# A change to a kernel

A Trainium2 kernel in Tile. Each change is traced through the code before it is run; then its result is given, and at the end why.

## The inputs

From the reference program:

~~~python
kernel_name = 'mk_prb_d1_jaxref_r4_ecfbfb'
def setup_inputs(seed: int=0):
    np.random.seed(seed)
    _w = jnp.asarray
    def _L0_attn_setup():
        import jax, jax.numpy as jnp
        import numpy as np
        DIM = 512
        HIDDEN = 704
        EPS = 1e-05
        key = jax.random.key(seed)
        ks = jax.random.split(key, 8)
        B, T = (4, 512)
        x = jax.random.normal(ks[0], (B, T, DIM), dtype=jnp.float32)
        Wk = jax.random.normal(ks[1], (HIDDEN, DIM), dtype=jnp.float32) / np.sqrt(DIM)
        Wr = jax.random.normal(ks[2], (HIDDEN, DIM), dtype=jnp.float32) / np.sqrt(DIM)
        Wv = jax.random.normal(ks[3], (DIM, HIDDEN), dtype=jnp.float32) / np.sqrt(HIDDEN)
        time_mix_k = jnp.ones((DIM,), dtype=jnp.float32)
        time_mix_r = jnp.ones((DIM,), dtype=jnp.float32)
        time_decay = jax.random.uniform(ks[4], (HIDDEN,), dtype=jnp.float32, minval=-0.1, maxval=-0.01)
        ln_gamma = jnp.ones((DIM,), dtype=jnp.float32)
        ln_beta = jnp.zeros((DIM,), dtype=jnp.float32)
        return {'x': x, 'time_mix_k': time_mix_k, 'time_mix_r': time_mix_r, 'Wk': Wk, 'Wr': Wr, 'Wv': Wv, 'time_decay': time_decay, 'ln_gamma': ln_gamma, 'ln_beta': ln_beta}
    _L0_attn_in = _L0_attn_setup()
    def _L0_ffn_setup():
        import jax, jax.numpy as jnp
        import numpy as np
        key = jax.random.key(seed)
        k1, k2, k3, k4, k5 = jax.random.split(key, 5)
        B, L, H, N = (2, 512, 512, 2048)
        x = jax.random.normal(k1, (B, L, H), dtype=jnp.float32)
        W0 = jax.random.normal(k2, (N, H), dtype=jnp.float32) * (1.0 / np.sqrt(H))
        bias0 = jax.random.normal(k3, (N,), dtype=jnp.float32) * 0.02
        W1 = jax.random.normal(k4, (H, N), dtype=jnp.float32) * (1.0 / np.sqrt(N))
        bias1 = jax.random.normal(k5, (H,), dtype=jnp.float32) * 0.02
        return {'x': x, 'W0': W0, 'bias0': bias0, 'W1': W1, 'bias1': bias1}
    _L0_ffn_in = _L0_ffn_setup()
    _d = {'L0_attn_x': _L0_attn_in['x'], 'L0_attn_time_mix_k': _L0_attn_in['time_mix_k'], 'L0_attn_time_mix_r': _L0_attn_in['time_mix_r'], 'L0_attn_Wk': _L0_attn_in['Wk'], 'L0_attn_Wr': _L0_attn_in['Wr'], 'L0_attn_Wv': _L0_attn_in['Wv'], 'L0_attn_time_decay': _L0_attn_in['time_decay'], 'L0_attn_ln_gamma': _L0_attn_in['ln_gamma'], 'L0_attn_ln_beta': _L0_attn_in['ln_beta'], 'L0_ffn_W0': _L0_ffn_in['W0'], 'L0_ffn_bias0': _L0_ffn_in['bias0'], 'L0_ffn_W1': _L0_ffn_in['W1'], 'L0_ffn_bias1': _L0_ffn_in['bias1']}
    _x0 = _d['L0_attn_x']
    _d['L0_attn_x'] = jax.random.normal(jax.random.fold_in(jax.random.key(seed), 1), (4, 1024, 512), dtype=_x0.dtype)
    del _x0
    return _d
~~~

## The kernel

This version passes the check below.

~~~python
from collections import defaultdict
from contextlib import ExitStack
from functools import partial
import concourse.bass as bass
import concourse.tile as tile
from concourse import mybir
from concourse.masks import make_identity
from concourse._compat import with_exitstack
F16 = mybir.dt.float16
F32 = mybir.dt.float32
F32R = mybir.dt.float32r
I32 = mybir.dt.int32
AF = mybir.ActivationFunctionType
ALU = mybir.AluOpType
P = 128
EPS = 1e-5
@with_exitstack
def time_mix_and_gelu_ffn(
    ctx: ExitStack,
    tc: tile.TileContext,
    x: bass.AP,
    mix_k: bass.AP,
    mix_r: bass.AP,
    wkT: bass.AP,
    wrT: bass.AP,
    wvT: bass.AP,
    decay: bass.AP,
    gamma: bass.AP,
    beta: bass.AP,
    w0T: bass.AP,
    bias0: bass.AP,
    w1T: bass.AP,
    bias1: bass.AP,
    out: bass.AP,
):
    nc = tc.nc
    B, T, C = x.shape
    HID = wkT.shape[1]
    N = w0T.shape[1]
    TB = 512
    NS = TB // P
    NC = C // P
    NN = N // P
    Q = 32
    S = 4096.0
    MASK = -4096
    NF = HID // P
    H0 = NF * P
    HF = P // 2
    assert HID - H0 == HF and TB == C
    blocks = [(b, t) for b in range(B) for t in range(0, T, TB)]
    LAST = len(blocks) - 1
    def pool(name, bufs, **kw):
        return ctx.enter_context(tc.tile_pool(name=name, bufs=bufs, **kw))
    wide = pool("wide", 1)
    const = pool("const", 1)
    ps_mm = pool("ps_mm", 4, space=bass.MemoryType.PSUM)
    ps_e = pool("ps_e", 4, space=bass.MemoryType.PSUM)
    dram = pool("dram", 1, space=bass.MemoryType.DRAM)
    def part(name, dtype=F32R, tag="q", bufs=48):
        return wide.tile([P, TB], dtype, tag=tag, name=name, bufs=bufs)
    def temp(name):
        return const.tile([P, TB], F32, tag="s", name=name, bufs=5)
    def small(shape, tag, name, bufs=2):
        return const.tile(shape, F32, tag=tag, name=name, bufs=bufs)
    def bank(name):
        return ps_mm.tile([P, TB], F32, tag="mm", name=name)
    def tokens_of(i, s):
        b, t0 = blocks[i]
        return b, slice(t0 + s * P, t0 + (s + 1) * P)
    def load_x(i, name, amid=lambda: None):
        xs = const.tile([P, NS, C], F32, tag="x", name=f"{name}_{i}")
        for s in range(NS):
            if s == NS // 2:
                amid()
            b, rows = tokens_of(i, s)
            nc.sync.dma_start(xs[:, s, :], x[b, rows, :])
        return xs
    FIRST = 3
    sources = (wkT, wrT)
    raw_w = {}
    def load_raw(kind, h):
        w = part(f"w{'kr'[kind]}_{h}", F32)
        raw_w[kind, h] = w.rearrange("p (c k) -> p c k", c=NC)
        src = sources[kind].rearrange("(c p) k -> p c k", p=P)
        nc.sync.dma_start(raw_w[kind, h], src[:, :, h * P : (h + 1) * P])
    x_now = load_x(0, "x", lambda: [load_raw(0, h) for h in range(FIRST)])
    ident = part("ident", F32)[:, :P]
    make_identity(nc, ident)
    nhalf = const.tile([P, NS], F32, name="nhalf")
    nc.vector.memset(nhalf, -0.5)
    eps_sb = const.tile([P, 1], F32, name="eps_sb")
    nc.vector.memset(eps_sb, EPS)
    mix_rows = part("mix_rows", F32)[: 2 * NC, :P]
    mix_sb = const.tile([P, 2 * NC], F32, name="mix_sb")
    rest_sb = const.tile([P, 2 * NC], F32, name="rest_sb")
    mk_sb, mr_sb = mix_sb[:, :NC], mix_sb[:, NC:]
    ND = NF + 1
    late_rows = part("late_rows", F32)[: ND + NN, :P]
    nc.vector.memset(late_rows[:, HF:], 0.0)
    late_sb = const.tile([P, ND + NN], F32, name="late_sb")
    w_sb, b0_sb = late_sb[:, :ND], late_sb[:, ND:]
    def rows_of(ap):
        return ap.rearrange("(c p) -> c p", p=P)
    nc.scalar.dma_start(mix_rows[:NC], rows_of(mix_k))
    nc.scalar.dma_start(mix_rows[NC:], rows_of(mix_r))
    nc.scalar.dma_start(late_rows[:NF], rows_of(decay[:H0]))
    nc.scalar.dma_start(late_rows[NF:ND, :HF], decay[H0:].rearrange("(c p) -> c p", p=HF))
    nc.scalar.dma_start(late_rows[ND:], rows_of(bias0))
    for h in range(FIRST, NF):
        load_raw(0, h)
    for h in range(NF):
        load_raw(1, h)
    raw_half = part("raw_half", F32).rearrange("p (two c k) -> p two c k", two=2, c=NC)
    for kind, src in enumerate(sources):
        nc.sync.dma_start(
            raw_half[:, kind], src.rearrange("(c p) k -> p c k", p=P)[:, :, H0:]
        )
    wv_sb = const.tile([P, NF + 1, C], F32, name="wv_sb")
    gamma_sb = const.tile([P, C], F32, name="gamma_sb")
    beta_sb = const.tile([P, C], F32, name="beta_sb")
    b1_sb = const.tile([P, C], F32, name="b1_sb")
    def load_late_constants():
        for h in range(NF):
            nc.sync.dma_start(wv_sb[:, h, :], wvT[h * P : (h + 1) * P, :])
        for half in range(2):
            nc.sync.dma_start(wv_sb[half * HF : (half + 1) * HF, NF, :], wvT[H0:, :])
        nc.sync.dma_start(gamma_sb, gamma.partition_broadcast(P))
        nc.sync.dma_start(beta_sb, beta.partition_broadcast(P))
        nc.sync.dma_start(b1_sb, bias1.partition_broadcast(P))
    def split(hi, lo, raw):
        nc.scalar.copy(hi, raw)
        nc.vector.tensor_sub(lo, raw, hi.bitcast(F32))
    G = TB // P
    w0 = {}
    w0_raw = {}
    def load_w0(g, c, **home):
        w0_raw[c, g] = raw = part(f"w0raw_{g}_{c}", F32, **home)
        nc.sync.dma_start(raw, w0T[c * P : (c + 1) * P, g * TB : (g + 1) * TB])
    def split_w0(g, c):
        w0[c, g] = part(f"w0h_{c}_{g}"), part(f"w0l_{c}_{g}")
        split(*w0[c, g], w0_raw.pop((c, g)))
    w1_dram = [dram.tile([P, 2, C], F32R, name=f"w1d_{n}") for n in range(NN)]
    w1_raw = {}
    stores = []
    def store_weights():
        while stores:
            nc.sync.dma_start(*stores.pop(0))
    def load_w1_raw(n):
        w1_raw[n] = part(f"w1raw_{n}", F32)
        nc.sync.dma_start(w1_raw[n], w1T[n * P : (n + 1) * P, :])
    def load_w1(i, n):
        if i == LAST and n >= NN - 2:
            parts = [part(f"w1_{i}_{n}_{p}") for p in range(2)]
            for p in range(2):
                nc.sync.dma_start(parts[p].bitcast(F32), w1_dram[n][:, p, :].bitcast(F32))
            return parts
        w1 = wide.tile([P, 2, C], F32R, tag="w1", name=f"w1_{i}_{n}", bufs=2)
        if i == 0:
            split(w1[:, 0, :], w1[:, 1, :], w1_raw.pop(n))
            stores.append((w1_dram[n].bitcast(F32), w1.bitcast(F32)))
        else:
            nc.sync.dma_start(w1.bitcast(F32), w1_dram[n].bitcast(F32))
        return [w1[:, p, :] for p in range(2)]
    kr_dram = {
        (kind, h): [dram.tile([P, TB], F32R, name=f"krd_{kind}_{h}_{p}") for p in range(3)]
        for kind in range(2)
        for h in range(NF)
    }
    half_w = [part(f"half_w_{kind}", tag="half", bufs=2) for kind in range(2)]
    half_w = [w.rearrange("p (c two k) -> p c two k", c=NC, two=2) for w in half_w]
    def truncated(raw, name):
        u = temp(name)
        nc.vector.tensor_scalar(u.bitcast(I32), raw.bitcast(I32), MASK, None, ALU.bitwise_and)
        return u
    def split_kr(kind, h):
        raw = raw_w.pop((kind, h)).rearrange("p c k -> p (c k)")
        name = f"{kind}_{h}"
        u = truncated(raw, f"wu_{name}")
        d = temp(f"wd_{name}")
        nc.vector.tensor_sub(d, raw, u)
        terms = [part(f"wt_{name}_{p}", tag="kr", bufs=6) for p in range(3)]
        nc.scalar.copy(terms[0], u)
        nc.scalar.activation(terms[1], d, AF.Copy, scale=S)
        nc.vector.scalar_tensor_tensor(terms[2], d, -S, u, ALU.mult, ALU.add)
        for p in range(3):
            stores.append((kr_dram[kind, h][p].bitcast(F32), terms[p].bitcast(F32)))
    def split_half():
        u = truncated(raw_half.rearrange("p two c k -> p (two c k)"), "half_u")
        u = u.rearrange("p (two c k) -> p two c k", two=2, c=NC)
        for kind in range(2):
            nc.scalar.copy(half_w[kind][:, :, 0, :], u[:, kind])
            nc.vector.tensor_sub(half_w[kind][:, :, 1, :], raw_half[:, kind], u[:, kind])
    def load_kr(j, kind, h):
        terms = [part(f"kr_{j}_{kind}_{h}_{p}", tag="kr", bufs=6) for p in range(3)]
        for p in range(3):
            nc.sync.dma_start(terms[p].bitcast(F32), kr_dram[kind, h][p].bitcast(F32))
        return [t.rearrange("p (c k) -> p c k", c=NC) for t in terms]
    def split_x(raw, name):
        u = truncated(raw, f"u{name}")
        h, l, m = (part(f"{p}{name}") for p in "hlm")
        nc.scalar.copy(h, u)
        nc.vector.tensor_sub(l, raw, u)
        nc.vector.scalar_tensor_tensor(m, l.bitcast(F32), -S, u, ALU.mult, ALU.add)
        return h, l, m
    xnT = const.tile([P, NC, TB + 1], F32, name="xnT")
    last = const.tile([P, NC, 1], F32, name="last")
    carry = const.tile([P, NF + 1], F32, name="carry")
    def rstd_of(var, name):
        n = var.shape[1]
        r = small([P, n], f"rstd{n}", name)
        nc.gpsimd.tensor_scalar_add(r, var, EPS)
        nc.gpsimd.tensor_tensor(r, r, nhalf[:, :n], ALU.pow)
        return r
    def stats_of(mv, s, src, name):
        st6 = small([P, 6], "st6", name)
        nc.vector.bn_stats(st6, src)
        nc.vector.bn_aggr(mv[:, s, :], st6)
    def normalize(dst, src, mean, rstd):
        nc.vector.tensor_scalar(dst, src, mean, rstd, ALU.subtract, ALU.mult)
    norm = {}
    def norm_stats(i, xs):
        mv = small([P, NS, 2], "mv", f"mvx_{i}")
        for s in range(NS):
            stats_of(mv, s, xs[:, s, :], f"stx_{i}_{s}")
        norm[i] = mv, rstd_of(mv[:, :, 1], f"rx_{i}")
    def norm_apply(i, xs):
        mv, rstd = norm.pop(i)
        for s in range(NS):
            normalize(xs[:, s, :], xs[:, s, :], mv[:, s, 0:1], rstd[:, s : s + 1])
    def transposed(xn, first=0, end=(P // Q) ** 2):
        src = xn.rearrange("p s (c i a) -> p s c i a", c=NC, a=Q)
        dst = xnT[:, :, 1:].rearrange("p c (s j b) -> p s c j b", s=NS, b=Q)
        for k in range(first, end):
            j, i = divmod(k, P // Q)
            nc.vector.transpose(
                dst[i * Q : (i + 1) * Q, :, :, j, :],
                src[j * Q : (j + 1) * Q, :, :, i, :],
            )
    x16s, xks, xrs = {}, {}, {}
    def mixed(i, c):
        t0 = blocks[i][1]
        now = xnT[:, c, 1:]
        if t0 > 0:
            nc.gpsimd.tensor_copy(xnT[:, c, 0:1], last[:, c, :])
        else:
            nc.vector.tensor_copy(xnT[:, c, 0:1], now[:, 0:2][:, 1:2])
        x16s[i, c] = const.tile([P, TB], F16, tag="x16", name=f"x16_{i}_{c}", bufs=4)
        nc.scalar.copy(x16s[i, c], now)
        if t0 + TB < T:
            nc.gpsimd.tensor_copy(last[:, c, :], xnT[:, c, TB : TB + 1])
        xx = temp(f"xx_{i}_{c}")
        nc.vector.tensor_sub(xx, xnT[:, c, :TB], now)
        if i == 1:
            dsts = part(f"xk_{i}_{c}", F32), part(f"xr_{i}_{c}", F32)
        else:
            dsts = temp(f"xk_{i}_{c}"), now
        for dst, m in zip(dsts, (mk_sb, mr_sb)):
            nc.vector.scalar_tensor_tensor(
                dst, xx, m[:, c : c + 1], now, ALU.mult, ALU.add
            )
        xks[i, c] = dsts[0] if i == 1 else split_x(dsts[0], f"k_{i}_{c}")
        xrs[i, c] = dsts[1]
    def split_xr(i, c):
        xrs[i, c] = split_x(xrs[i, c], f"r_{i}_{c}")
    def ffn_input(i):
        xf = [part(f"xf_{i}_{c}", tag="xf", bufs=4) for c in range(NC)]
        for c in range(NC):
            nc.scalar.copy(xf[c], x16s.pop((i, c)))
        return xf
    def product(dst, w, src, c):
        return nc.tensor.matmul(dst, w[:, c, :], src, start=(c == 0), stop=(c == NC - 1))
    def first_inputs(xs, behind):
        pts = [ps_e.tile([P, TB], F32, tag="pe", name=f"pt_0_{c}") for c in range(NC)]
        idle = bank("idle")
        tiny = bank("small")
        mix_t, late_t = tiny[:, : 2 * NC], tiny[:, 2 * NC : 2 * NC + ND + NN]
        mv = small([P, NS, 2], "mv", "mvx_0")
        dev = small([P, NS], f"rstd{NS}", "rx_0")
        rstds = {}
        for c in range(NC):
            xks[0, c] = part(f"xk_0_{c}", F32)
            xrs[0, c] = part(f"xr_0_{c}", F32)
        zeros = nc.const_aps.tensor(0.0, (P, P), F32)
        def busy(n):
            for _ in range(n):
                nc.tensor.matmul(idle[:, :P], zeros, zeros, start=True, stop=True)
        def stats(s):
            stats_of(mv, s, xs[:, s, :], f"stx_0_{s}")
            rstds[s] = rstd_of(mv[:, s, 1:], f"rx_0_{s}")
        def first_stats():
            sixes = [small([P, 6], "st6", f"stx_0_{s}") for s in range(2)]
            rstds[0] = dev[:, :1]
            nc.vector.bn_stats(sixes[0], xs[:, 0, :])
            nc.vector.bn_aggr(mv[:, 0, :], sixes[0])
            nc.scalar.activation(rstds[0], mv[:, 0, 1:], AF.Sqrt, bias=eps_sb)
            nc.vector.bn_stats(sixes[1], xs[:, 1, :])
            nc.vector.reciprocal(rstds[0], rstds[0])
            normalized(0, slice(0, P))
            normalized(0, slice(P, C))
            nc.vector.bn_aggr(mv[:, 1, :], sixes[1])
            rstds[1] = rstd_of(mv[:, 1, 1:], "rx_0_1")
        def normalized(s, cols=slice(0, C)):
            normalize(xs[:, s, cols], xs[:, s, cols], mv[:, s, 0:1], rstds[s])
        def turned(s):
            for c in range(NC):
                nc.tensor.transpose(
                    pts[c][:, s * P : (s + 1) * P], xs[:, s, c * P : (c + 1) * P], ident
                )
        def mixed_first(kind, c, a, b):
            src = pts[c]
            dst = (xks, xrs)[kind][0, c]
            scaled_x = dst if kind == 0 else temp(f"ar_0_{c}")
            j = kind * NC + c
            m = mix_sb[:, j : j + 1]
            scaled = nc.scalar.activation(
                scaled_x[:, a:b], src[:, a:b], AF.Identity, scale=rest_sb[:, j : j + 1]
            )
            def add(a, b, before):
                return nc.vector.scalar_tensor_tensor(
                    dst[:, a:b], src[:, before], m, scaled_x[:, a:b], ALU.mult, ALU.add
                )
            if a == 0:
                add(0, 1, slice(1, 2))
                a = 1
            return scaled, add(a, b, slice(a - 1, b - 1))
        def products(c, cols):
            for h, pk in enumerate(pks):
                product(pk[:, cols], raw_w[0, h], xks[0, c][:, cols], c)
        with tc.manual_schedule(
            engines={nc.scalar.engine, nc.vector.engine, nc.tensor.engine}
        ):
            nc.scalar.activation(dev[:, 1:2], eps_sb, AF.Sqrt)
            busy(10)
            nc.tensor.transpose(mix_t, mix_rows, ident[: 2 * NC, : 2 * NC])
            first_stats()
            nc.scalar.copy(mix_sb, mix_t)
            nc.scalar.activation(rest_sb, mix_t, AF.Identity, bias=1.0, scale=-1.0)
            turned(0)
            nc.tensor.transpose(late_t, late_rows, ident[: ND + NN, : ND + NN])
            busy(1)
            pks = [bank(f"pk_0_{h}") for h in range(FIRST)]
            for s in range(NS):
                cols = slice(s * P, (s + 1) * P)
                for c in range(NC):
                    if c == NC // 2 and s + 1 < NS:
                        normalized(s + 1)
                    mixed_first(0, c, cols.start, cols.stop)
                for c in range(NC):
                    if c == NC - 1 and s + 1 < NS:
                        turned(s + 1)
                    products(c, cols)
                if s == 0:
                    nc.scalar.copy(late_sb, late_t)
                    nc.scalar.activation(w_sb, w_sb, AF.Exp)
                    nc.scalar.activation(w_sb, w_sb, AF.Exp, scale=-1.0)
                if s + 2 < NS:
                    stats(s + 2)
            for c in range(NC):
                scaled, added = mixed_first(1, c, 0, TB)
        behind.enter_context(tc.issue_after(scaled.ins))
        behind.enter_context(tc.issue_after(added.ins))
        def first_x16s():
            for c, pt in enumerate(pts):
                x16s[0, c] = const.tile([P, TB], F16, tag="x16", name=f"x16_0_{c}", bufs=4)
                nc.scalar.copy(x16s[0, c], pt)
                nc.scalar.copy(last[:, c, :], pt[:, TB - 1 :])
        return first_x16s, pks
    gs, ghs, ks = {}, {}, {}
    def scanned(j, h, hw, dst, src):
        t0 = blocks[j][1]
        nc.vector.tensor_tensor_scan(
            dst[:hw],
            w_sb[:hw, h : h + 1].to_broadcast([hw, TB]),
            src[:hw],
            0.0 if t0 == 0 else carry[:hw, h : h + 1],
            ALU.mult,
            ALU.add,
        )
        if t0 + TB < T:
            nc.gpsimd.tensor_copy(carry[:hw, h : h + 1], dst[:hw, TB - 1 : TB])
    def state_tile(j, h):
        gs[j, h] = const.tile([P, TB], F32, tag="g", name=f"g_{j}_{h}", bufs=NF)
        return gs[j, h]
    def gated_half(j, st, r):
        def tokens(ap, odd):
            return ap.rearrange("p (s two t) -> p s two t", two=2, t=P)[:, :, odd, :]
        ghs[j] = const.tile([P, NS // 2, P], F32, tag="gh", name=f"gh_{j}")
        for odd in range(2):
            nc.vector.tensor_mul(
                ghs[j][odd * HF : (odd + 1) * HF], tokens(st[:HF], odd), tokens(r, odd)
            )
    def raw_k(j, h, pk=None):
        if pk is None:
            pk = bank(f"pk_{j}_{h}")
            for c in range(NC):
                product(pk, raw_w[0, h], xks[j, c], c)
        def after():
            rk = temp(f"rk_{j}_{h}")
            nc.scalar.activation(rk, pk, AF.Relu)
            scanned(j, h, P, state_tile(j, h), rk)
        return after
    def raw_r(j, h):
        pr = bank(f"pr_{j}_{h}")
        for c in range(NC):
            state["pr"] = product(pr, raw_w[1, h], xrs[j, c], c)
        def after():
            nc.vector.tensor_mul(gs[j, h], gs[j, h], pr)
        return after
    def raw_halves(j, sums):
        for c in range(NC):
            for q, sum_ in enumerate(sums):
                rows = slice(q * HF, (q + 1) * HF)
                for out_, kind, src in (
                    (sum_[:HF], 0, xks[j, c]),
                    (sum_[HF:], 1, xrs[j, c]),
                ):
                    nc.tensor.matmul(
                        out_,
                        raw_half[rows, kind, c, :],
                        src[rows],
                        start=(c == 0),
                        stop=(c == NC - 1),
                    )
        def after():
            both = temp(f"kr_{j}")
            nc.scalar.copy(both, sums[0])
            nc.vector.tensor_add(both, both, sums[1])
            rk, st = temp(f"rk_{j}_{NF}"), temp(f"st_{j}_{NF}")
            nc.scalar.activation(rk[:HF], both[:HF], AF.Relu)
            scanned(j, NF, HF, st, rk)
            gated_half(j, st, both[HF:])
        return after
    def three_pass(j, kind, h):
        xs = xks if kind == 0 else xrs
        w = ks.pop((j, kind, h))
        pa, pb = bank(f"pa_{j}_{kind}_{h}"), bank(f"pb_{j}_{kind}_{h}")
        for c in range(NC):
            for p in range(2):
                nc.tensor.matmul(
                    pa,
                    w[p][:, c, :],
                    xs[j, c][p],
                    start=(c == 0 and p == 0),
                    stop=(c == NC - 1 and p == 1),
                )
        for c in range(NC):
            product(pb, w[2], xs[j, c][2], c)
        def after():
            a, y = temp(f"a_{j}_{kind}_{h}"), temp(f"y_{j}_{kind}_{h}")
            nc.scalar.activation(a, pa, AF.Copy, scale=1.0 + 1.0 / S)
            nc.vector.scalar_tensor_tensor(y, pb, -1.0 / S, a, ALU.mult, ALU.add)
            if kind == 0:
                nc.scalar.activation(y, y, AF.Relu)
                scanned(j, h, P, state_tile(j, h), y)
            else:
                nc.vector.tensor_mul(gs[j, h], gs[j, h], y)
        return after
    def half_pass(j, kind):
        xs = xks if kind == 0 else xrs
        w = half_w[kind]
        pa = bank(f"ph_{j}_{kind}")
        for c in range(NC):
            for p in range(2):
                nc.tensor.matmul(
                    pa,
                    w[:, c].rearrange("p two k -> p (two k)"),
                    xs[j, c][p],
                    start=(c == 0 and p == 0),
                    stop=(c == NC - 1 and p == 1),
                )
        def after():
            a, y = temp(f"a_{j}_{kind}_{NF}"), temp(f"y_{j}_{kind}_{NF}")
            nc.scalar.copy(a[:HF], pa[HF:])
            nc.vector.tensor_add(y[:HF], pa[:HF], a[:HF])
            if kind == 0:
                nc.scalar.activation(y[:HF], y[:HF], AF.Relu)
                ks[j] = temp(f"st_{j}_{NF}")
                scanned(j, NF, HF, ks[j], y)
            else:
                gated_half(j, ks.pop(j), y[:HF])
        return after
    pos, zs, xres = {}, {}, {}
    def out_full(i, s):
        pos[s] = bank(f"po_{i}_{s}")
        for h in range(NF):
            nc.tensor.matmul(
                pos[s],
                gs[i, h][:, s * P : (s + 1) * P],
                wv_sb[:, h, :],
                start=(h == 0),
                stop=False,
            )
    def out_halves(i, pair):
        for s in pair:
            rows = slice(s % 2 * HF, (s % 2 + 1) * HF)
            for t in range(0, P, HF):
                nc.tensor.matmul(
                    pos[s][t : t + HF],
                    ghs[i][rows, s // 2, t : t + HF],
                    wv_sb[rows, NF, :],
                    start=False,
                    stop=True,
                )
    def residual(i, s):
        po = pos.pop(s)
        mv = small([P, 1, 2], "mv1", f"mvy_{i}_{s}", 4)
        stats_of(mv, 0, po, f"sty_{i}_{s}")
        rstd = rstd_of(mv[:, :, 1], f"ry_{i}_{s}")
        z = const.tile([P, C], F32, tag="z", name=f"z_{i}_{s}", bufs=NS)
        nc.vector.scalar_tensor_tensor(
            z, po, mv[:, 0, 0:1], gamma_sb, ALU.subtract, ALU.mult
        )
        zs[i, s] = z
        def rest():
            nc.vector.scalar_tensor_tensor(z, z, rstd, beta_sb, ALU.mult, ALU.add)
            nc.vector.tensor_add(z, z, xres[i][:, s, :])
        return rest
    def out_piece(i, s):
        out_full(i, s)
        if s % 2 == 0:
            return lambda: None
        pair = (s - 1, s)
        out_halves(i, pair)
        def after():
            rests = [residual(i, s) for s in pair]
            for rest in rests:
                rest()
        return after
    def rounded(i, s, sum_, cols=slice(0, C), base=None):
        e16 = const.tile([P, C], F16, tag="e16", name=f"e16_{i}_{s}_{cols.start}", bufs=4)
        e16 = e16[:, : cols.stop - cols.start]
        nc.vector.tensor_add(e16, sum_, (b1_sb if base is None else base)[:, cols])
        return e16
    def finish(i, s, e16, cols=slice(0, C), stores=1):
        z = zs[i, s]
        b, rows = tokens_of(i, s)
        nc.vector.tensor_add(z[:, cols], z[:, cols], e16)
        width = (cols.stop - cols.start) // stores
        for c0 in range(cols.start, cols.stop, width):
            cut = slice(c0, c0 + width)
            nc.sync.dma_start(out[b, rows, cut], z[:, cut])
    def up(i, n):
        pd = bank(f"pd_{i}_{n}")
        g, k = divmod(n, G)
        for c in range(NC):
            for p in range(2):
                nc.tensor.matmul(
                    pd,
                    w0[c, g][p][:, k * P : (k + 1) * P],
                    xf[c],
                    start=(c == 0 and p == 0),
                    stop=(c == NC - 1 and p == 1),
                )
        def after():
            d16 = const.tile([P, TB], F16, tag="d16", name=f"d16_{i}_{n}")
            nc.scalar.activation(d16, pd, AF.Gelu, bias=b0_sb[:, n : n + 1])
            if i == LAST and n >= NN - 2:
                d = part(f"d_{i}_{n}")
            else:
                d = part(f"d_{i}_{n}", tag="d", bufs=3)
            nc.scalar.copy(d, d16)
            return d
        return after
    def down(n, s, d, w1, first=0, end=NN, sum_=None, cols=slice(0, C)):
        for p in range(2):
            nc.tensor.matmul(
                pe[s] if sum_ is None else sum_,
                d[:, s * P : (s + 1) * P],
                w1[p][:, cols],
                start=(n == first and p == 0),
                stop=(n == end - 1 and p == 1),
            )
    def end_by_columns(s, chunks, base):
        first = NN - len(chunks)
        for half in range(2):
            cols = slice(half * C // 2, (half + 1) * C // 2)
            sum_ = bank(f"end_{s}_{half}")[:, : C // 2]
            for n, operands in chunks:
                down(n, s, *operands, first=first, sum_=sum_, cols=cols)
            finish(LAST, s, rounded(LAST, s, sum_, cols, base), cols)
    AHEAD = 2
    state = {}
    behind = ExitStack()
    first_x16s, pks = first_inputs(x_now, behind)
    for h in range(NF):
        raw_k(0, h, pks[h] if h < FIRST else None)()
        raw_r(0, h)()
    first_x16s()
    xf = ffn_input(0)
    with tc.issue_after(state["pr"].ins):
        sums = [ps_e.tile([P, TB], F32, tag="pe", name=f"pkr_0_{q}") for q in range(2)]
        raw_halves(0, sums)()
    for g in range(2):
        for c in range(NC):
            load_w0(g, c)
            split_w0(g, c)
    for n in range(AHEAD):
        load_w1_raw(n)
    load_late_constants()
    x_now = load_x(1, "x")
    waiting = [(up(0, n)(), load_w1(0, n)) for n in range(AHEAD)]
    norm_stats(1, x_now)
    norm_apply(1, x_now)
    transposed(x_now)
    for c in range(NC):
        load_w0(2, c)
        split_w0(2, c)
    behind.close()
    for n in range(AHEAD, AHEAD + 2):
        load_w1_raw(n)
    followers = []
    e16s = []
    with tc.manual_schedule(engines={nc.tensor.engine, nc.sync.engine}):
        for i in range(len(blocks)):
            j, j2 = i + 1, i + 2
            tail = 4 if i == LAST else 0
            by_columns = range(NS // 2, NS) if tail else ()
            pieces, bg, pre = {}, defaultdict(list), defaultdict(list)
            def put(n, fn, *args):
                bg[n].append(lambda: fn(*args))
            if i == 0:
                def first_res():
                    xres[0] = load_x(0, "xres")
                put(0, first_res)
            for s in range(NS):
                pieces[s] = [out_piece, i, s]
            if j <= LAST:
                if i == 0:
                    order = [(0, h) for h in range(NF)] + [(1, h) for h in range(NF)]
                    for k, (kind, h) in enumerate(order):
                        pieces[4 + k + kind] = [(raw_k, raw_r)[kind], j, h]
                        put(5 + k, split_kr, kind, h)
                    pieces[9] = [
                        lambda j: raw_halves(j, [bank(f"pkr_{j}_{q}") for q in range(2)]), j
                    ]
                    put(13, split_half)
                    for c in range(NC):
                        put(c, mixed, j, c)
                        put(4 + c, partial(load_w0, tag="kr", bufs=6), 3, c)
                        put(6 + c, split_w0, 3, c)
                else:
                    order = [(0, h) for h in range(NF)] + [(1, h) for h in range(NF)]
                    for k, (kind, h) in enumerate(order):
                        pieces[4 + k + 2 * kind] = [three_pass, j, kind, h]
                        def fetch(kind, h):
                            ks[j, kind, h] = load_kr(j, kind, h)
                        put((2, 3)[k] if k < 2 else 2 + k + 2 * (k > 6), fetch, kind, h)
                    pieces[9] = [half_pass, j, 0]
                    pieces[10] = [half_pass, j, 1]
                    for c in range(1, NC):
                        put(c - 1, mixed, j, c)
                    put(4, split_xr, j, 0)
                    put(8, split_xr, j, 1)
                    put(9, split_xr, j, 2)
                    put(9, split_xr, j, 3)
            if j2 <= LAST:
                def fetch_x():
                    state["x"] = load_x(j2, "x")
                put(5, fetch_x)
                put(6, lambda: norm_stats(j2, state["x"]))
                put(7, lambda: norm_apply(j2, state["x"]))
                for n, ks_ in enumerate((0, 5, 10, 16)[:-1]):
                    end = (5, 10, 16)[n]
                    put((8 if i == 0 else 10) + n, lambda a, b: transposed(state["x"], a, b), ks_, end)
                put(13, mixed, j2, 0)
            if j <= LAST:
                def fetch_res():
                    xres[j] = load_x(j, "xres")
                put(14, fetch_res)
            pe = [ps_e.tile([P, C], F32, tag="pe", name=f"pe_{i}_{s}") for s in range(NS)]
            for n in range(NN):
                ahead = n + AHEAD
                if ahead == NN and j <= LAST:
                    xf = ffn_input(j)
                nxt = (i, ahead) if ahead < NN else (j, ahead - NN)
                gelu = up(*nxt) if nxt[0] <= LAST else None
                for follow in followers:
                    follow()
                followers = []
                if gelu:
                    d = gelu()
                if n == 0:
                    for s, e16 in enumerate(e16s):
                        finish(i - 1, s, e16)
                    e16s = []
                if n < NN - tail:
                    operands = waiting.pop(0)
                    for s in range(NS):
                        down(n, s, *operands, end=NN - tail if s in by_columns else NN)
                if gelu:
                    waiting.append((d, load_w1(*nxt)))
                if n in pieces:
                    fn, *args = pieces[n]
                    followers.append(fn(*args))
                if i == 0 and n + 4 < NN:
                    load_w1_raw(n + 4)
                for fn in bg[n]:
                    fn()
                store_weights()
            if not tail:
                e16s = [rounded(i, s, pe[s]) for s in range(NS)]
    with tc.manual_schedule(engines={nc.tensor.engine, nc.vector.engine}):
        chunks = list(zip(range(NN - tail, NN), waiting))
        bases = {}
        for s in by_columns:
            bases[s] = temp(f"base_{s}")
            nc.vector.tensor_add(bases[s], pe[s], b1_sb)
        for s in range(NS):
            if s in by_columns:
                end_by_columns(s, chunks, bases[s])
            else:
                for n, operands in chunks:
                    down(n, s, *operands)
                finish(LAST, s, rounded(LAST, s, pe[s]), stores=2)
_TRANSPOSED = {"L0_attn_Wk", "L0_attn_Wr", "L0_attn_Wv", "L0_ffn_W0", "L0_ffn_W1"}
_INS = [
    "L0_attn_x",
    "L0_attn_time_mix_k",
    "L0_attn_time_mix_r",
    "L0_attn_Wk",
    "L0_attn_Wr",
    "L0_attn_Wv",
    "L0_attn_time_decay",
    "L0_attn_ln_gamma",
    "L0_attn_ln_beta",
    "L0_ffn_W0",
    "L0_ffn_bias0",
    "L0_ffn_W1",
    "L0_ffn_bias1",
]
def kernel(**inputs):
    import numpy as np
    import concourse.bacc as bacc
    from concourse.bass_utils import run_bass_kernel_spmd
    nc = bacc.Bacc("TRN2", target_bir_lowering=False, num_devices=1)
    arrays, args = {}, []
    for name in _INS:
        a = np.asarray(inputs[name])
        a = np.ascontiguousarray(a.T if name in _TRANSPOSED else a)
        arrays[f"in_{name}"] = a
        args.append(
            nc.dram_tensor(
                f"in_{name}", a.shape, mybir.dt.from_np(a.dtype), kind="ExternalInput"
            ).ap()
        )
    shape = inputs["L0_attn_x"].shape
    args.append(nc.dram_tensor("out", shape, F32, kind="ExternalOutput").ap())
    with tile.TileContext(nc) as tc:
        time_mix_and_gelu_ffn(tc, *args)
    r = run_bass_kernel_spmd(nc, [arrays], core_ids=[0])
    return r.results[0]["out"]
~~~

## The check

Each version is built for the chip and then run in the instruction-level simulator with its race detector on. The run must end, and the outputs must be finite and agree with the reference within bounds. A version can fail by a data race, a semaphore race, a deadlock, NaN or inf, wrong values, a read of memory that it has not written, or a refusal by the build. The simulator fills memory that was never written with NaN and refuses most reads of bytes that still belong to an earlier tile. Tile gives a tile its slot at its first write; tiles of one tag take their slots in the order in which the code first writes them, while other ready work may be reordered; a deadlock over slots is found when the kernel is built.

## Change 1, to the kernel above

~~~diff
--- before.py
+++ after.py
@@ -219,11 +219,13 @@
     def normalize(dst, src, mean, rstd):
         nc.vector.tensor_scalar(dst, src, mean, rstd, ALU.subtract, ALU.mult)
     norm = {}
-    def norm_stats(i, xs):
-        mv = small([P, NS, 2], "mv", f"mvx_{i}")
-        for s in range(NS):
-            stats_of(mv, s, xs[:, s, :], f"stx_{i}_{s}")
-        norm[i] = mv, rstd_of(mv[:, :, 1], f"rx_{i}")
+    def norm_stats(i, xs, *ss):
+        if 0 in ss:
+            norm[i] = small([P, NS, 2], "mv", f"mvx_{i}")
+        for s in ss:
+            stats_of(norm[i], s, xs[:, s, :], f"stx_{i}_{s}")
+        if NS - 1 in ss:
+            norm[i] = norm[i], rstd_of(norm[i][:, :, 1], f"rx_{i}")
     def norm_apply(i, xs):
         mv, rstd = norm.pop(i)
         for s in range(NS):
@@ -583,36 +585,59 @@
     state = {}
     behind = ExitStack()
     first_x16s, pks = first_inputs(x_now, behind)
-    for h in range(NF):
-        raw_k(0, h, pks[h] if h < FIRST else None)()
-        raw_r(0, h)()
-    first_x16s()
-    xf = ffn_input(0)
-    with tc.issue_after(state["pr"].ins):
-        sums = [ps_e.tile([P, TB], F32, tag="pe", name=f"pkr_0_{q}") for q in range(2)]
-        raw_halves(0, sums)()
     for g in range(2):
         for c in range(NC):
             load_w0(g, c)
-            split_w0(g, c)
+    x_now = load_x(1, "x")
     for n in range(AHEAD):
         load_w1_raw(n)
     load_late_constants()
-    x_now = load_x(1, "x")
-    waiting = [(up(0, n)(), load_w1(0, n)) for n in range(AHEAD)]
-    norm_stats(1, x_now)
-    norm_apply(1, x_now)
-    transposed(x_now)
     for c in range(NC):
         load_w0(2, c)
-        split_w0(2, c)
+    load_w1_raw(AHEAD)
+    engines = {e.engine for e in (nc.tensor, nc.vector, nc.scalar, nc.sync)}
+    with tc.manual_schedule(engines=engines):
+        for h in range(FIRST):
+            raw_k(0, h, pks[h])()
+        first_x16s()
+        xf = ffn_input(0)
+        def split_w0s(g, *cs):
+            for c in cs:
+                split_w0(g, c)
+        def stats_1(*ss):
+            for s in ss:
+                norm_stats(1, x_now, s)
+        between = iter(
+            (
+                lambda: split_w0s(0, 0, 1),
+                lambda: (split_w0s(0, 2, 3), stats_1(0)),
+                lambda: stats_1(1, 2, 3),
+                lambda: split_w0s(1, 0, 1),
+                lambda: norm_apply(1, x_now),
+                lambda: (split_w0s(1, 2, 3), transposed(x_now, 0, 2)),
+                lambda: transposed(x_now, 2, 6),
+            )
+        )
+        for h in range(FIRST):
+            raw_r(0, h)()
+            next(between)()
+        for h in range(FIRST, NF):
+            for piece in (raw_k, raw_r):
+                piece(0, h)()
+                next(between)()
+        sums = [ps_e.tile([P, TB], F32, tag="pe", name=f"pkr_0_{q}") for q in range(2)]
+        follow = raw_halves(0, sums)
+        ups = [up(0, n) for n in range(AHEAD)]
+        w1s = [load_w1(0, n) for n in range(AHEAD)]
+        follow()
+        waiting = [(gelu(), w1) for gelu, w1 in zip(ups, w1s)]
     behind.close()
-    for n in range(AHEAD, AHEAD + 2):
-        load_w1_raw(n)
     followers = []
     e16s = []
-    with tc.manual_schedule(engines={nc.tensor.engine, nc.sync.engine}):
-        for i in range(len(blocks)):
+    for i in range(len(blocks)):
+        with tc.manual_schedule(
+            engines=engines if i == 0 else {nc.tensor.engine, nc.sync.engine}
+        ):
             j, j2 = i + 1, i + 2
             tail = 4 if i == LAST else 0
             by_columns = range(NS // 2, NS) if tail else ()
@@ -622,6 +647,9 @@
             if i == 0:
                 def first_res():
                     xres[0] = load_x(0, "xres")
+                put(0, lambda: transposed(x_now, 6))
+                put(0, lambda: (split_w0(2, 0), split_w0(2, 1)))
+                put(1, lambda: (split_w0(2, 2), split_w0(2, 3)))
                 put(0, first_res)
             for s in range(NS):
                 pieces[s] = [out_piece, i, s]
@@ -658,7 +686,7 @@
                 def fetch_x():
                     state["x"] = load_x(j2, "x")
                 put(5, fetch_x)
-                put(6, lambda: norm_stats(j2, state["x"]))
+                put(6, lambda: norm_stats(j2, state["x"], *range(NS)))
                 put(7, lambda: norm_apply(j2, state["x"]))
                 for n, ks_ in enumerate((0, 5, 10, 16)[:-1]):
                     end = (5, 10, 16)[n]
@@ -688,15 +716,17 @@
                     operands = waiting.pop(0)
                     for s in range(NS):
                         down(n, s, *operands, end=NN - tail if s in by_columns else NN)
-                if gelu:
+                if gelu and i > 0:
                     waiting.append((d, load_w1(*nxt)))
                 if n in pieces:
                     fn, *args = pieces[n]
                     followers.append(fn(*args))
-                if i == 0 and n + 4 < NN:
-                    load_w1_raw(n + 4)
+                if i == 0 and ahead + 1 < NN:
+                    load_w1_raw(ahead + 1)
                 for fn in bg[n]:
                     fn()
+                if i == 0:
+                    waiting.append((d, load_w1(*nxt)))
                 store_weights()
             if not tail:
                 e16s = [rounded(i, s, pe[s]) for s in range(NS)]
~~~

### Trace

1. The diff, hunk by hunk.
   - `norm_stats` takes chunk indices. It touches tags `mv`, `st6`, `rstd4` and the dict `norm`.
   - Prologue: the loads of x_1 (tag `x`), `w0raw` groups 0 to 2 and `w1raw` 0 to 2 move ahead. The projections, `split_w0`, stats, transposes, halves, `up` and `load_w1` go into a `manual_schedule` over tensor, vector, scalar and sync.
   - Main loop: one `manual_schedule` per `i`. For `i == 0` it covers all four engines; later ones cover tensor and sync.
   - `bg[0]` and `bg[1]` gain the remaining transposes and the group 2 splits.
   - The `norm_stats` call for j2 passes `*range(NS)`.
   - For `i == 0`, `load_w1` moves behind `bg`, and the raw load is `ahead + 1`.

2. `norm_stats`. The calls for block 1 are s=0, then 1, 2, 3. The first stores the `mv` tile. The last replaces it by `(mv, rstd)`, after all four `bn_aggr` writes. `range(NS)` does both in one call. `norm.pop(i)` in `norm_apply` therefore finds a tuple.

3. Does `next(between)` run out? The iterator has 7 entries. The calls are 3 (`raw_r`, h=0..2) plus 2×2 (h=3, 4), which is 7. Transposes cover k = 0-1, 2-5 and 6-15 with the default end of 16, so all of `xnT[:, :, 1:]` is written before `mixed(1, 0)`, which is appended to `bg[0]` after `transposed(x_now, 6)`.

4. Tag `x` has one slot (pool bufs 1). x_1 waits for the PE transposes of x_0. `xres_0` is loaded by `first_res`, put after the final transposes of x_1, so x_1's last reader precedes it in code. Nothing is held across.

5. Tag `q`, 48 slots. Before the new block: 10 `raw_w`, `raw_half`, `ident`, `mix_rows`, `late_rows`, 8 xk/xr, 12 `w0raw` and 3 `w1raw` make 37. Three of these are released by then, leaving 34. Eight splits add one each: 42. The two w1 splits and the end of the halves bring it to 32. At n=3 of i=0: 24 w0 + 10 + 1 + 8 + 2 = 45. At n=9, after `split_kr(0,4)` and `split_w0(3,3)`: 32 + 5 + 1 + 8 + 2 = 48, even with xk_1 still counted. It fits.

6. Tag `w1`, two slots, and the deferred stores. `load_w1(0,2)` at the end of n=0 needs the slot of w1_0. Its last readers are `down(0, ...)`, already issued on tensor, and the DMA that `store_weights()` issues just after, on sync. Does sync reach that store? Ahead of it stand `load_w1_raw(3)` and the `xres_0` loads. Those wait for vector transposes that come before the w1_2 split in vector order. The store of w1_0 needs only its own data. With order kept per engine there is no circle here.

7. PSUM tag `mm`, four banks. In n=2, po_0, po_1 and pd are live: 3. In n=10 the two halves banks and pd make 3. Tag `pe`: the pts are last read in `first_x16s`, before `sums` is written. Both hold. Tag `d`, three slots: d0, d1 and d2 at n=0, and `down(0)` frees d0 before d3.

8. Tag `kr`, six slots. At n=6, w0raw c0 and c1 plus three stored terms are held when three more terms are wanted. The stores of the earlier terms were issued at the end of n=5, so they drain.

9. Tag `x16`, `bufs=4`. Scalar is newly held to code order, so liveness must fit in that order. The writes are `nc.scalar.copy(x16s[i, c], now)` in `mixed`, and the last reads are `nc.scalar.copy(xf[c], x16s.pop((i, c)))` in `ffn_input`, on the same engine. In the prologue x16_0_0..3 are written by `first_x16s` and read at once by `ffn_input(0)`. At i=0, n=0..3, `put(c, mixed, j, c)` writes x16_1_0..3: four slots, all full.

10. When are they read? `if ahead == NN and j <= LAST: xf = ffn_input(j)` with `AHEAD = 2` fires at n=14. Yet `put(13, mixed, j2, 0)`, with j2 = 2 ≤ LAST = 7, runs in `bg[13]`. It creates x16_2_0, the fifth tile of the tag, one trip before any of x16_1_c is read.

11. Could anything else free a slot? The only readers of x16_1_c are the four scalar copies of `ffn_input(1)`. The scalar sequence in code order is: `copy(x16_2_0)`, then the copies in `split_x` and in the w1 split, then at n=14 `copy(xf_1_0, x16_1_0)`. The first cannot start until a slot frees, and the slot frees only by an instruction behind it in the same fixed order. Before the change the block held only `{nc.tensor.engine, nc.sync.engine}`, so the scalar copies of `ffn_input(1)`, ready once the `up(0, 15)` matmuls free `xf`, could be placed before the blocked copy. With `engines if i == 0` that freedom is gone. For i ≥ 1 scalar is free again, but i=0 comes first.

12. Remaining places. Tag `s` has five slots, and its users in i=0 hold three at most (`both`, `rk`, `st`; or `xx`, `xk`, `u`). Tag `g`: gs[0] is last read at n=3 and g_1_0 is written at n=5. Tag `z`: four tiles for four slots, with z_1 first written after `finish(0, ...)`. In DRAM, w1_dram[0] is stored in n=0 and read at n=14 under tracked dependence. `waiting.append` for i=0 always has a `d`, as `nxt` is at most (1, 1).

13. Weighing. Arithmetic and data flow look intact, and new reads have writers. The circle over `x16` holds on every schedule that keeps scalar in code order, which is what the new engine set asks for. It should be found at build as a slot deadlock, before any values exist. The residual doubt is only whether `manual_schedule`, whose body is not printed, holds to strict order. The forecast is a deadlock at i=0, n=13.

Verdict before the run: it deadlocks (chance of passing: 6 in 100).

### Result

The version deadlocked.

~~~text
DeadlockException: Deadlock detected!
Tile x16_2_0_1414 (needed by I-1415, InstTensorCopy from kernel.py::251) is waiting for a slot of tag 'x16' of pool 'const' (bufs=4); all of that tag's slots are held by x16_1_0_668, x16_1_1_724, x16_1_2_788, x16_1_3_834.
If the tiles on a line above must be live at the same time, raise bufs= for their tag or give some of them another tag.
  line 779, in kernel: with tile.TileContext(nc) as tc:
~~~

## Trying a fix

Steps 10 and 11 found this. The message's x16_2_0_1414 is the tile of mixed(2, 0) in bg[13]; its holders x16_1_0 to x16_1_3 fill bufs=4 until ffn_input(1) at n=14. For i=0 that mixing must follow ffn_input(1), without freeing scalar order.

~~~diff
--- before.py
+++ after.py
@@ -692,5 +692,5 @@
                     end = (5, 10, 16)[n]
                     put((8 if i == 0 else 10) + n, lambda a, b: transposed(state["x"], a, b), ks_, end)
-                put(13, mixed, j2, 0)
+                put(14 if i == 0 else 13, mixed, j2, 0)
             if j <= LAST:
                 def fetch_res():
~~~

At n=14 ffn_input(1) reads all four x16_1 tiles before bg[14] writes x16_2_0. The xnT transposes end at n=10, and mixed(2, 1) comes in the next i. Tag q then holds 32 w0 tiles, at most 8 xk_1 and xr_1, one raw_w and the 3 new parts, 44 of 48. Tag s needs xx, xk and u. The main risk is a later fault that the deadlock hid, above all where block 0 hands over to the schedule of i=1. Chance of passing: 82 in 100.

The patched version passed the check.

The pass confirms that x16_2_0 was asked for one trip too early at i=0, and that no hidden fault stops the patched version, which was not run on a chip. The patch cures the fault for the check. It gives up one trip of lead for `mixed(2, 0)`; the engine set stays. A fifth slot for `x16` would be another place to mend, if space allows; no run tested that.

## Why change 1 failed

Under manual order, a write that waits for a slot must not stand ahead of an access that has to finish before a slot is free. That access may be on the same engine, as here, or be reached through a chain of waits over other engines. The rule comes from the message, a slot wait with all slots held, and from `engines=engines if i == 0`. The `put(13, ...)` line was safe before because the block covered only `{nc.tensor.engine, nc.sync.engine}`, so the scalar copies of `ffn_input(1)` could go ahead.

On a chip. The build stops while the instructions are being ordered, so no program exists and nothing reaches a chip.

The trace in hindsight. Steps 9 to 11 decided it, naming the tag, the fifth tile and the trip. The message confirms the tag and the fifth tile. It names no trip, but the patched version, which moves that write from trip 13 to trip 14 at i=0 and passes, bears the trip out. Together they answer the doubt in step 13 about whether `manual_schedule` keeps scalar in code order.

Step 5 holds. From 42, the two w1 splits release two `w1raw` tiles and the end of the halves releases the eight xk/xr tiles of block 0, which gives 32. The counts of 45 at n=3 and 48 at n=9 also fit the 48 slots.

Step 6 reaches the right end, but its "Those" takes in too much: only the `xres_0` loads wait for the vector transposes, since `load_w1_raw(3)` fills a tile of tag `q`, which no transpose of x_1 reads. The rest of the step fits the code: `nxt` at n=0 is (0, 2), and w1_0 is stored by the `store_weights()` call that follows `load_w1(0, 2)` in trip 0.

Before the run, that `manual_schedule` is strict was an assumption, its body not printed.

To carry over. When a change puts another engine under manual order, walk each tag whose slots can run out. For each write that needs a used slot, check that the last accesses to the earlier tile do not wait, in engine order or through other engines, for that write. An access later in code on another engine may free the slot, as the store of w1_0 in step 6 does, if nothing ahead of it waits for the write.
